# A change to a kernel

A Trainium2 kernel in raw Bass. Each change is traced through the code before it is run; then its result is given, and at the end why.

## The inputs

From the reference program:

~~~python
kernel_name = 'mk_prb_d1_jaxref_r4_1e84d6'
_drawn_inputs = setup_inputs
def setup_inputs(seed: int=0):
    np.random.seed(seed)
    _w = jnp.asarray
    def _L0_attn_setup():
        import jax, jax.numpy as jnp
        import numpy as np
        N_HEADS = 16
        HEAD_DIM = 64
        ROPE_THETA = 10000.0
        EPS = 1e-06
        def _rmsnorm(x, w):
            rms = jnp.sqrt(jnp.mean(jnp.square(x), axis=-1, keepdims=True) + EPS)
            return x / rms * w
        def _rope(x, cos, sin):
            x1, x2 = jnp.split(x, 2, axis=-1)
            return jnp.concatenate([x1 * cos - x2 * sin, x1 * sin + x2 * cos], axis=-1)
        key = jax.random.key(seed)
        ks = jax.random.split(key, 3)
        B, T, C = (2, 512, 256)
        x = jax.random.normal(ks[0], (B, T, C), dtype=jnp.float32)
        wqkv = jax.random.normal(ks[1], (3 * N_HEADS * HEAD_DIM, C), dtype=jnp.float32) * C ** (-0.5)
        wo = jax.random.normal(ks[2], (C, N_HEADS * HEAD_DIM), dtype=jnp.float32) * (N_HEADS * HEAD_DIM) ** (-0.5)
        q_norm_w = jnp.ones((HEAD_DIM,), dtype=jnp.float32)
        k_norm_w = jnp.ones((HEAD_DIM,), dtype=jnp.float32)
        return {'x': x, 'wqkv': wqkv, 'wo': wo, 'q_norm_w': q_norm_w, 'k_norm_w': k_norm_w}
    _L0_attn_in = _L0_attn_setup()
    def _L0_ffn_setup():
        import jax, jax.numpy as jnp
        import numpy as np
        B, S, H, E = (2, 2048, 256, 8)
        SCALE = 0.5
        key = jax.random.key(seed)
        k1, k2 = jax.random.split(key)
        x = jax.random.normal(k1, (B, S, H), dtype=jnp.float32)
        gate_w = jax.random.normal(k2, (E, H), dtype=jnp.float32) * 0.02
        coeff = SCALE * (1.0 + 0.05 * jnp.arange(E, dtype=jnp.float32))
        expert_w = coeff[:, None, None] * jnp.eye(H, dtype=jnp.float32)
        return {'x': x, 'gate_w': gate_w, 'expert_w': expert_w}
    _L0_ffn_in = _L0_ffn_setup()
    _d = {'L0_attn_x': _L0_attn_in['x'], 'L0_attn_wqkv': _L0_attn_in['wqkv'], 'L0_attn_wo': _L0_attn_in['wo'], 'L0_attn_q_norm_w': _L0_attn_in['q_norm_w'], 'L0_attn_k_norm_w': _L0_attn_in['k_norm_w'], 'L0_ffn_gate_w': _L0_ffn_in['gate_w'], 'L0_ffn_expert_w': _L0_ffn_in['expert_w']}
    _x0 = _d['L0_attn_x']
    _d['L0_attn_x'] = jax.random.normal(jax.random.fold_in(jax.random.key(seed), 1), (16, 512, 256), dtype=_x0.dtype)
    del _x0
    return _d
def setup_inputs(seed=0):
    import zlib
    import numpy as np
    out = dict(_drawn_inputs(seed))
    spreads = {'L0_attn_q_norm_w': (1.0, 0.6), 'L0_attn_k_norm_w': (1.0, 0.6)}
    factors = {}
    for name, (base, spread) in spreads.items():
        noise = np.random.default_rng([zlib.crc32(name.encode()), seed]).standard_normal(out[name].shape)
        drawn = base * np.exp(spread * noise) if base else spread * noise
        out[name] = jnp.asarray(drawn.astype(out[name].dtype))
    for name, factor in factors.items():
        out[name] = (out[name] * factor).astype(out[name].dtype)
    return out
~~~

## The kernel

This version passes the check below. Parts that the changes do not touch are left out, as marked.

~~~python
# ... lines 1 to 4 stand in the diff
from concourse.alu_op_type import AluOpType as ALU
ACT = mybir.ActivationFunctionType
AX = mybir.AxisListType
F32 = mybir.dt.float32
# ... lines 9 to 14 stand in the diff
HEADS_OF_PAIR = 2
PAIRS = HEADS // HEADS_OF_PAIR
SCALE = D ** -0.5
RMS_EPS = 1e-6
LN_EPS = 1e-5
# ... lines 20 to 30 stand in the diff
    def __call__(self, sem, by=1):
        self.n[sem] = self.n.get(sem, 0) + by
        return self.n[sem]
def block_program(nc, x, wqkv_t, wo_t, norm_w, rope_cos, rope_sin, expert_t, out):
    B, T, C = x.shape
    NT = T // P
    NC = C // P
# ... lines 38 to 44 stand in the diff
        def sb(name, shape, dt=F32):
            return ctx.enter_context(nc.sbuf_tensor(name, shape, dt))
# ... lines 47 to 53 stand in the diff
        nw = sb("nw", [P, 2, D])
# ... lines 55 to 67 stand in the diff
        ln_rstd = sb("ln_rstd", [P, NT])
# ... lines 69 to 75 stand in the diff
        qk_rot = sb("qk_rot", [P, NT, 2 * PW])
# ... lines 77 to 87 left out
        row_inv = sb("row_inv", [P, NT, 2, D])
# ... lines 89 to 94 stand in the diff
        ps_o = ctx.enter_context(nc.psum_tensor("ps_o", [P, 512], F32))
        s_consts_dve = sem("s_consts_dve")
        s_iota_dve = sem("s_iota_dve")
        s_pool_self = sem("s_pool_self")
# ... lines 99 to 104 left out
        s_x_free = sem("s_x_free")
# ... lines 106 to 109 left out
        s_xt_hi = sem("s_xt_hi")
        s_xt_lo = sem("s_xt_lo")
# ... lines 112 to 115 left out
        s_products = sem("s_products")
# ... lines 117 to 125 left out
        s_prob_t = sem("s_prob_t")
# ... lines 127 to 129 left out
        s_o = sem("s_o")
# ... lines 131 to 143 stand in the diff
            return u % PAIRS
        def batch_of(u):
            return u // PAIRS
        def gate_cols(u):
            return E if pair_of(u) == 0 else 0
        def tile(t):
            return slice(t * P, (t + 1) * P)
        def width(k):
# ... lines 152 to 176 stand in the diff
            cols = PAIRS * 3 * PW // 2
# ... lines 178 to 187 stand in the diff
                             (t_sin[:, :, 0, :], rope_sin)):
                sp.dma_start(dst, src).then_inc(s_consts_dve, 16)
            for n, (dst, src) in enumerate(weight_chunks()):
                if n >= 2:
# ... lines 192 to 223 stand in the diff
            def rotate(u, t):
                cos, sin, rot = [y.rearrange("p (h two d) -> p h two d", two=2, d=D // 2)
                                 for y in (qk_cos[:, t % 2, :], qk_sin[:, t % 2, :], qk_rot[:, t, :])]
                pool.wait_ge(s_products, NT * u + t + 1)
# ... lines 228 to 230 left out
            def scale(u, ts):
                pool.wait_ge(s_sums, NT * u + ts[-1] + 1)
                pool.tensor_tensor(rms_inv[:, ts[0]:ts[-1] + 1, :], ss[:, ts[0]:ts[-1] + 1, :], neg_half[:, :, :],
                                   ALU.pow).then_inc(s_pool_self, 1)
                pool.wait_ge(s_pool_self, seen(s_pool_self))
                for t in ts:
# ... lines 237 to 242 stand in the diff
                        pool.wait_ge(s_qk_t, 2 * (u + 1))
                    rotate(u + 1, 0)
                    rotate(u + 1, 1)
                    scale(u + 1, (0, 1))
                    rotate(u + 1, 2)
                    rotate(u + 1, 3)
# ... lines 249 to 254 stand in the diff
        @block.scalar
        def _(act):
# ... lines 257 to 263 stand in the diff
                n = NT * u + t
# ... lines 265 to 268 left out
                if gate:
                    act.activation(scores_g[:, t, :], ps_g[qkv_bank(u, t)][:, 0:E], ACT.Copy).then_inc(s_gate, 1)
                act.activation(v[:, u % 3, t, :], ps[:, 2 * PW:3 * PW], ACT.Copy).then_inc(s_v, 1)
            def take_qk(u):
                for n, dst in enumerate((k_t, q_t)):
                    act.wait_ge(s_qk_t, 2 * u + n + 1)
                    act.activation(dst[:, 0, :], ps_g[qk_bank(u, n)][:, :], ACT.Copy).then_inc(s_qk_hi, 1)
            def softmax(u, k):
                i, w, n = ITEMS[k], width(k), NT * u + k
                act.wait_ge(s_max, n + 1)
                for h in range(HEADS_OF_PAIR):
                    r = act.activation(prob[:, n % 2, h, 0:w], ps_s[:, h, 0:w], ACT.Exp, bias=neg_max[:, i, h:h + 1],
                                       scale=1.0, accum_out=row_sum[:, u % 2, i, h:h + 1])
                    r.then_inc(s_prob, 1)
            def take_pt(u, k):
                i, w = ITEMS[k], width(k)
                act.wait_ge(s_pt, NT * u + k + 1)
                act.activation(prob_t[:, :, 0:i + 1, tile(i)], ps_p[:, :, 0:w].rearrange("p h (j q) -> p h j q", q=P),
                               ACT.Copy).then_inc(s_prob_t, 1)
            def take_inverse(u):
                act.wait_ge(s_inv_ps, u + 1)
                if u >= 1:
                    act.wait_ge(s_o_n, u)
                act.activation(inv_t[:, :], ps_g[g_bank(u + 1, "inv")][:, :], ACT.Copy).then_inc(s_inv_t, 1)
# ... lines 293 to 299 stand in the diff
                    softmax(u, 0)
                if live(u + 1):
# ... lines 302 to 304 left out
                if live(u):
                    softmax(u, 1)
# ... lines 307 to 326 stand in the diff
        @block.tensor
        def _(pe):
            until = [(), (), ()]
            def bank(i, *released):
                for sem, n in until[i]:
                    pe.wait_ge(sem, n)
                until[i] = released
                return ps_g[i]
            def product(ps, lhs, rhs, parts):
                for c in parts:
                    for a, b in TERMS:
                        r = pe.matmul(ps, lhs(a, c), rhs(b, c), start=(c == parts[0] and (a, b) == TERMS[0]),
                                      stop=(c == parts[-1] and (a, b) == TERMS[-1]))
                return r
            def transpose_xn(b):
                pe.wait_ge(s_xn_pe, b + 1)
# ... lines 343 to 349 stand in the diff
                at = E - gate + pair_of(u) * 3 * PW
# ... lines 351 to 369 stand in the diff
                r.then_inc(s_proj, 1)
            def transpose_qk(u):
                pe.wait_ge(s_scaled, u + 1)
                for n in range(2):
                    ps = bank(qk_bank(u, n), (s_qk_lo, 2 * u + n + 1))
                    for t in range(NT):
                        r = pe.transpose(ps[:, tile(t)], qk_rot[:, t, tile(1 - n)], ident[:, :])
                    r.then_inc(s_qk_t, 1)
            def scores(u, k):
# ... lines 379 to 383 left out
                for m, (a, b) in enumerate(TERMS):
                    for h in range(HEADS_OF_PAIR):
                        rows = slice(h * D, (h + 1) * D)
                        pe.matmul(ps_s[:, h, 0:w], q_t[rows, a, tile(i)], k_t[rows, b, 0:w],
                                  start=(m == 0), stop=(m == 2))
                for h in range(HEADS_OF_PAIR):
                    r = pe.matmul(ps_s[:, h, tile(i)], ident_b[:, :], mask_b[:, :], start=False, stop=True,
                                  skip_group_check=True)
                r.then_inc(s_scores, 1)
            def transpose_probs(u, k):
                n = NT * u + k
                pe.wait_ge(s_prob, 2 * (n + 1))
                if n >= 1:
                    pe.wait_ge(s_prob_t, n)
                for h in range(HEADS_OF_PAIR):
# ... lines 399 to 414 stand in the diff
                for i in range(NT):
                    r = pe.transpose(ps[:, tile(i)], row_inv[:, i, :, :].rearrange("p h d -> p (h d)"),
# ... lines 417 to 422 stand in the diff
                    transpose_probs(u - 1, 3)
                if live(u + 1):
                    qkv(u + 1, 0)
                    qkv(u + 1, 1)
                    qkv(u + 1, 2)
# ... lines 428 to 456 stand in the diff
            for u in units:
                unit(u)
        @block.vector
        def _(dve):
            seen = Seen(dve)
            def own(r):
                r.then_inc(s_dve_self, 1)
                dve.wait_ge(s_dve_self, seen(s_dve_self))
            def row_stats(b):
# ... lines 466 to 470 left out
                for t in range(NT):
                    r = dve.bn_aggr(ln_mv[:, t, :], ln_stat[:, t, :])
                own(r)
# ... lines 474 to 492 stand in the diff
                    r = dve.max(top[:, t, :], scores_g[:, t, :])
                own(r)
                for t in range(NT):
# ... lines 496 to 504 stand in the diff
                if n >= 2:
                    dve.wait_ge(s_rot, n - 1)
                src = ps_g[qkv_bank(u, t)][:, gate:gate + 2 * PW].rearrange("p (n h d) -> p n h d", n=2, h=2)
# ... lines 508 to 510 left out
                r.then_inc(s_products, 1)
                dve.tensor_reduce(ss[:, t, :], qk_sq[:, t % 2, :, :], AX.X, ALU.add).then_inc(s_sums, 1)
            def take_qk(u):
                for n, dst in enumerate((k_t, q_t)):
                    dve.wait_ge(s_qk_hi, 2 * u + n + 1)
                    dve.tensor_tensor(dst[:, 1, :], ps_g[qk_bank(u, n)][:, :], dst[:, 0, :].bitcast(F32), ALU.subtract)\
                        .then_inc(s_qk_lo, 1)
            def row_max(u, k):
                i, w = ITEMS[k], width(k)
                dve.wait_ge(s_scores, NT * u + k + 1)
                dve.tensor_reduce(neg_max[:, i, :], ps_s[:, :, 0:w], AX.X, ALU.max, negate=True).then_inc(s_max, 1)
# ... lines 522 to 526 left out
            def normalise_o(u):
                dve.wait_ge(s_inv_t, u + 1)
                dve.wait_ge(s_o, u + 1)
                dve.tensor_tensor(o_n[:, :], ps_o[:, :], inv_t[:, :], ALU.mult).then_inc(s_o_n, 1)
            def take_o(u):
# ... lines 532 to 558 stand in the diff
                if live(u + 1):
# ... lines 560 to 562 left out
                if live(u):
# ... lines 564 to 575 stand in the diff
                    if pair_of(u) == STATS_PAIR:
# ... lines 577 to 592 stand in the diff
            own(dve.tensor_scalar(nw[:, 0, :], nw[:, 0, :], SCALE * D, None, ALU.mult))
            for table in (t_cos, t_sin):
                own(dve.tensor_copy(table[:, :, 1, :], table[:, :, 0, :]))
                for t in range(NT):
                    dve.tensor_tensor(table[:, t, :, :], table[:, t, :, :], nw[:, :, :], ALU.mult)
            for n, (dst, src) in enumerate(weight_chunks()):
                dve.wait_ge(w_loaded[n % 2], 16 * (n // 2 + 1))
                w = staged[:, (n % 2) * chunk:(n % 2) * chunk + src.free_size()]
                own(dve.tensor_copy(dst[:, 0, :], w))
# ... lines 602 to 607 stand in the diff
def rope_tables(T, half):
    f = np.float32
    expo = (np.arange(0, 2 * half, 2, dtype=f) / f(2 * half)).astype(np.float64)
    inv = (1.0 / (10000.0 ** expo).astype(f).astype(np.float64)).astype(f)
    ang = (np.arange(T, dtype=f)[:, None] * inv).astype(np.float64)
    return np.cos(ang).astype(f), np.sin(ang).astype(f)
def kernel(**inputs):
# ... lines 615 to 617 left out
    B, T, C = x.shape
# ... lines 619 to 621 left out
    wo_t = np.asarray(inputs["L0_attn_wo"]).reshape(C, PAIRS, 2 * D).transpose(2, 1, 0)
# ... lines 623 to 625 left out
    expert_t = np.asarray(inputs["L0_ffn_expert_w"]).reshape(-1, C, ncp, P).transpose(3, 2, 0, 1)
# ... lines 627 to 637 left out
    args = [nc.dram_tensor(k, a.shape, mybir.dt.from_np(a.dtype), kind="ExternalInput").ap() for k, a in arrays.items()]
    args.append(nc.dram_tensor("out", x.shape, F32, kind="ExternalOutput").ap())
# ... lines 640 to 642 left out
~~~

## The check

Each version is built for the chip and then run in the instruction-level simulator with its race detector on. The run must end, and the outputs must be finite and agree with the reference within bounds. A version can fail by a data race, a semaphore race, a deadlock, NaN or inf, wrong values, a read of memory that it has not written, or a refusal by the build. The simulator fills memory that was never written with NaN and refuses most reads of bytes that still belong to an earlier tile.

## Change 1, to the kernel above

~~~diff
--- before.py
+++ after.py
@@ -1,4 +1,5 @@
 from contextlib import ExitStack
+from functools import lru_cache
 import numpy as np
 import concourse.bass as bass
 from concourse import mybir
@@ -9,6 +10,7 @@
 F32R = mybir.dt.float32r
 BF16 = mybir.dt.bfloat16
 U32 = mybir.dt.uint32
+I32 = mybir.dt.int32
 P = 128
 HEADS = 16
 D = 64
@@ -20,11 +22,12 @@
 MASKED = -1e30
 TERMS = ((0, 0), (0, 1), (1, 0))
 ITEMS = (1, 3, 2, 0)
-USES = ("qkv0", "qkv1", "qkv2", "qkv3", "inv", "proj", "experts0", "xt0", "xt1", "kt", "qt", "experts1")
+GROUP = 2
 STATS_PAIR = 4
 NORM_PAIR = 5
 XT_PAIR = 6
 START_PAIR = 7
+CHOOSE_PAIR = 0
 class Seen:
     def __init__(self, eng):
         self.eng, self.n = eng, {}
@@ -38,7 +41,10 @@
     E = expert_t.shape[2]
     PW = 2 * D
     U = B * PAIRS
-    assert PW == P and E == PAIRS and C == 2 * P and T == 512
+    G = B // GROUP
+    GT = GROUP * NT
+    NS = GT + E - 1
+    assert PW == P and E == PAIRS and C == 2 * P and T == 512 and B % GROUP == 0 and GROUP == 2
     x_rows = x.rearrange("b (t p) c -> b p t c", p=P)
     out_rows = out.rearrange("b (t p) c -> b p t c", p=P)
     with ExitStack() as ctx:
@@ -47,7 +53,6 @@
         def sem(name):
             return ctx.enter_context(nc.semaphore(name))
         w_qkv = sb("w_qkv", [P, 2, NC, E + PAIRS * 3 * PW], F32R)
-        w_exp = sb("w_exp", [P, 2, NC, E, C], F32R)
         w_out = sb("w_out", [P, 2, PAIRS, C], F32R)
         t_cos = sb("t_cos", [P, NT, 2, D])
         t_sin = sb("t_sin", [P, NT, 2, D])
@@ -55,13 +60,17 @@
         ident = sb("ident", [P, P])
         ident_b = sb("ident_b", [P, P], BF16)
         mask_b = sb("mask_b", [P, P], BF16)
-        expert_no = sb("expert_no", [P, E])
-        expert_no_i = sb("expert_no_i", [P, E], mybir.dt.int32)
+        counts_i = sb("counts_i", [P, NS], I32)
+        tile_no = sb("tile_no", [P, NS])
+        thresholds = sb("thresholds", [P, GT])
+        tri_b = sb("tri_b", [P, P], BF16)
+        ones_b = sb("ones_b", [P, P], BF16)
+        before = sb("before", [P, E, E])
         neg_half = sb("neg_half", [P, 2, 4])
         xin = sb("xin", [P, NT, C])
-        xn = sb("xn", [P, NT, C])
-        acc = sb("acc", [P, 2, NT, C])
-        xn_t = sb("xn_t", [P, 2, 2, NC, T], F32R)
+        xn = sb("xn", [P, GROUP, NT, C])
+        acc = sb("acc", [P, 4, NT, C])
+        xn_t = sb("xn_t", [P, 2, NC, T], F32R)
         ln_stat = sb("ln_stat", [P, NT, 6])
         ln_mv = sb("ln_mv", [P, NT, 2])
         ln_ve = sb("ln_ve", [P, NT])
@@ -69,7 +78,25 @@
         top = sb("top", [P, NT, 8])
         top_i = sb("top_i", [P, NT, 8], U32)
         chosen = sb("chosen", [P, NT])
-        onehot = sb("onehot", [P, NT, E])
+        onehot = sb("onehot", [P, GT, E])
+        onehot_b = sb("onehot_b", [P, (GT + 1) * E], BF16)
+        rank = sb("rank", [P, GT + 1, E])
+        filled = sb("filled", [P, E, GT])
+        tiles_of_e = sb("tiles_of_e", [P, E])
+        earlier = sb("earlier", [P, E, E])
+        first_tile = sb("first_tile", [P, E])
+        end_tile = sb("end_tile", [P, E])
+        passed = sb("passed", [P, NS, E])
+        tile_expert = sb("tile_expert", [P, NS])
+        tile_expert_i = sb("tile_expert_i", [P, 2, NS], I32)
+        slot_of_e = sb("slot_of_e", [P, GT, E])
+        slot = sb("slot", [P, GT])
+        slot_i = sb("slot_i", [P, 2, GT], U32)
+        w_tile = sb("w_tile", [P, 2, 2, NC, C], F32R)
+        x_rows_s = sb("x_rows_s", [P, 2, C])
+        x_cols_s = sb("x_cols_s", [P, 2, 2, NC, P], F32R)
+        y_rows_s = sb("y_rows_s", [P, 2, C])
+        y_back = sb("y_back", [P, NT, C])
         scores_g = sb("scores_g", [P, NT, E])
         qk_cos = sb("qk_cos", [P, 2, 2 * PW])
         qk_sin = sb("qk_sin", [P, 2, 2 * PW])
@@ -89,6 +116,9 @@
         inv_t = sb("inv_t", [P, T])
         o_n = sb("o_n", [P, T])
         o_t = sb("o_t", [P, 2, 4, T], F32R)
+        w_dram = nc.dram_tensor("w_dram", [E, P, 2, NC, C], F32).ap()
+        x_dram = [nc.dram_tensor(f"x_dram{n}", [NS * P, C], F32).ap() for n in range(2)]
+        y_dram = [nc.dram_tensor(f"y_dram{n}", [NS * P, C], F32).ap() for n in range(2)]
         ps_g = [ctx.enter_context(nc.psum_tensor(f"ps_g{i}", [P, 512], F32)) for i in range(3)]
         ps_s = ctx.enter_context(nc.psum_tensor("ps_s", [P, 2, 512], F32))
         ps_p = ctx.enter_context(nc.psum_tensor("ps_p", [P, 2, 512], F32))
@@ -131,13 +161,33 @@
         s_o_n = sem("s_o_n")
         s_o_hi = sem("s_o_hi")
         s_o_lo = sem("s_o_lo")
+        s_onehot = sem("s_onehot")
+        s_rank = sem("s_rank")
+        s_rank_taken = sem("s_rank_taken")
+        s_slots = sem("s_slots")
+        s_x_zero = sem("s_x_zero")
+        s_zeroed = sem("s_zeroed")
+        s_scattered = sem("s_scattered")
+        s_xs_loaded = [sem(f"s_xs_loaded{i}") for i in range(2)]
+        s_w_tile = [sem(f"s_w_tile{i}") for i in range(2)]
+        s_we_loaded = [sem(f"s_we_loaded{i}") for i in range(2)]
+        s_we_split = sem("s_we_split")
+        s_we_stored = [sem(f"s_we_stored{i}") for i in range(2)]
+        s_wo_loaded = sem("s_wo_loaded")
+        s_wo_split = sem("s_wo_split")
+        s_xs_t = sem("s_xs_t")
+        s_xs_hi = sem("s_xs_hi")
+        s_xs_lo = sem("s_xs_lo")
         s_expert = sem("s_expert")
-        s_expert_added = sem("s_expert_added")
+        s_ys = sem("s_ys")
+        s_y_stored = [sem(f"s_y_stored{i}") for i in range(2)]
+        s_y_back = sem("s_y_back")
+        s_y_added = sem("s_y_added")
         s_proj = sem("s_proj")
         s_proj_added = sem("s_proj_added")
         s_out_stored = sem("s_out_stored")
         block = ctx.enter_context(nc.Block())
-        units = range(-1, U + 3)
+        units = range(-1, U + 4)
         def live(u):
             return 0 <= u < U
         def pair_of(u):
@@ -152,25 +202,67 @@
             return (ITEMS[k] + 1) * P
         def turns_x(u):
             return pair_of(u) == XT_PAIR and 0 <= batch_of(u) and batch_of(u) + 1 < B
+        def ranks_in(u):
+            return batch_of(u) // GROUP if live(u) and u % (GROUP * PAIRS) == PAIRS else None
+        def slots_in(u):
+            return ranks_in(u - 1)
+        @lru_cache(None)
+        def sorted_tiles(u):
+            found = []
+            for g in range(G):
+                for s in range(NS):
+                    if u == (U - 5 + s // 3 if g == G - 1 else g * GROUP * PAIRS + 11 + s):
+                        found.append(g * NS + s)
+            return tuple(found)
+        def back_in(u):
+            for b in range(B):
+                g, half = divmod(b, GROUP)
+                if u == (U + half if g == G - 1 else g * GROUP * PAIRS + 27 + half):
+                    return b
+            return None
+        def added_in(u):
+            if u == U + 3:
+                return B - 1
+            b = back_in(u - 1)
+            return None if b == B - 1 else b
+        def projection(u):
+            if not 3 <= u < U + 3:
+                return None
+            return divmod(u - 3, 2)
+        @lru_cache(None)
+        def uses(u):
+            found = []
+            if live(u + 1):
+                found += ["qkv0", "qkv1", "qkv2", "qkv3"]
+            tiles = sorted_tiles(u)
+            found += [f"xs{i}" for i in tiles[0:2]]
+            if live(u - 1):
+                found += ["inv"]
+            found += [f"ex{i}" for i in tiles[0:1]] + [f"xs{i}" for i in tiles[2:3]] + [f"ex{i}" for i in tiles[1:3]]
+            if live(u + 1):
+                found += ["kt", "qt"]
+            if turns_x(u):
+                found += ["xt0", "xt1"]
+            if ranks_in(u) is not None:
+                found += ["rank"]
+            if projection(u):
+                found += ["proj"]
+            return tuple(found)
+        @lru_cache(None)
+        def uses_until(u):
+            return NC if u < 0 else uses_until(u - 1) + len(uses(u - 1))
         def g_bank(u, use):
-            at = 0
-            for n in range(-1, u):
-                at += len(USES) if turns_x(n) else len(USES) - 2
-            uses = USES if turns_x(u) else [n for n in USES if n not in ("xt0", "xt1")]
-            return (at + uses.index(use)) % 3
+            return (uses_until(u) + uses(u).index(use)) % 3
         def qkv_bank(u, t):
             return g_bank(u - 1, f"qkv{t}")
         def qk_bank(u, n):
             return g_bank(u - 1, ("kt", "qt")[n])
         def xt_bank(b, c):
             return g_bank((b - 1) * PAIRS + XT_PAIR, f"xt{c}") if b else c
-        def expert_bank(u, t):
-            return g_bank(u, f"experts{t // 2}")
-        def projection(u):
-            if not 3 <= u < U + 3:
-                return None
-            group, half = divmod(u - 3, 2)
-            return group, half, g_bank(u, "proj")
+        def tile_unit(i):
+            return next(u for u in units if i in sorted_tiles(u))
+        def loads(i):
+            return 16 * (i // 2 + 1)
         chunk = 2 * P * NT * 2
         staged = prob_t[:, :, :, :].rearrange("p a t n -> p (a t n)")
         def weight_chunks():
@@ -178,10 +270,8 @@
             for c in range(NC):
                 for at, n in ((0, E + cols), (E + cols, cols)):
                     yield w_qkv[:, :, c, at:at + n], wqkv_t[:, c, at:at + n]
-            for c in range(NC):
-                yield (w_exp[:, :, c, :, :].rearrange("p a e n -> p a (e n)"),
-                       expert_t[:, c, :, :].rearrange("p e n -> p (e n)"))
-            yield (w_out[:, :, :, :].rearrange("p a h n -> p a (h n)"), wo_t.rearrange("p h n -> p (h n)"))
+        wo_raw = acc[:, 2:4, :, :].rearrange("p a t (n c) -> p (a t n) c", c=C)
+        we_raw = y_back[:, :, :].rearrange("p (n k) c -> p n k c", n=2)
         @block.sync
         def _(sp):
             for dst, src in ((xin[:, :, :], x_rows[0]), (nw[:, :, :], norm_w), (t_cos[:, :, 0, :], rope_cos),
@@ -192,32 +282,80 @@
                     sp.wait_ge(s_w_free, n - 1)
                 at = (n % 2) * chunk
                 sp.dma_start(staged[:, at:at + src.free_size()], src).then_inc(w_loaded[n % 2], 16)
-            for b in range(B + 1):
-                if 0 < b:
-                    for half in range(2):
-                        rows = slice(2 * half, 2 * half + 2)
-                        sp.wait_ge(s_proj_added, PAIRS * (b - 1) + PAIRS - 1 + half)
-                        sp.dma_start(out_rows[b - 1][:, rows, :], acc[:, (b - 1) % 2, rows, :]).then_inc(s_out_stored, 16)
-                if b + 1 < B:
+            sp.dma_start(wo_raw, wo_t).then_inc(s_wo_loaded, 16)
+            sp.wait_ge(s_x_zero, 1)
+            for n in range(2):
+                sp.dma_start(x_dram[n].rearrange("(s p) c -> p s c", p=P),
+                             xn[:, 1, 0:1, :].to_broadcast([P, NS, C])).then_inc(s_zeroed, 16)
+            for e in range(2):
+                sp.dma_start(we_raw[:, e, :, :], expert_t[:, :, e, :]).then_inc(s_we_loaded[e], 16)
+            def fetch(i):
+                g, s = divmod(i, NS)
+                if i >= 2:
+                    sp.wait_ge(s_xs_t, i - 1)
+                    sp.wait_ge(s_expert, i - 1)
+                sp.wait_ge(s_scattered, 16 * GT * (g + 1))
+                sp.dma_start(x_rows_s[:, i % 2, :], x_dram[g % 2][s * P:(s + 1) * P, :]).then_inc(s_xs_loaded[i % 2], 16)
+                sp.wait_ge(s_slots, g + 1)
+                for n in range(2):
+                    sp.wait_ge(s_we_stored[n], 16 * E // 2)
+                e = sp.value_load(tile_expert_i[0:1, g % 2, s:s + 1], min_val=0, max_val=E - 1)
+                sp.dma_start(w_tile[:, i % 2, :, :, :].rearrange("p a c n -> p (a c n)").bitcast(F32),
+                             w_dram[bass.ds(e, 1), :, :, :, :].rearrange("e p a c n -> p (e a c n)"))\
+                    .then_inc(s_w_tile[i % 2], 16)
+            def store(i):
+                g, s = divmod(i, NS)
+                sp.wait_ge(s_ys, i + 1)
+                sp.dma_start(y_dram[g % 2][s * P:(s + 1) * P, :], y_rows_s[:, i % 2, :]).then_inc(s_y_stored[i % 2], 16)
+            def unit(u):
+                if 0 <= u < E:
+                    sp.wait_ge(s_we_split, u + 1)
+                    sp.dma_start(w_dram[u], w_tile[:, u % 2, :, :, :].bitcast(F32)).then_inc(s_we_stored[u % 2], 16)
+                    if u + 2 < E:
+                        sp.dma_start(we_raw[:, u % 2, :, :], expert_t[:, :, u + 2, :]).then_inc(s_we_loaded[u % 2], 16)
+                b = batch_of(u) + 1
+                if pair_of(u) == START_PAIR and b + 1 < B:
                     sp.wait_ge(s_x_free, b + 1)
                     sp.dma_start(xin[:, :, :], x_rows[b + 1]).then_inc(s_x_loaded, 16)
-            sp.wait_ge(s_out_stored, 16 * 2 * B)
+                if u == E:
+                    fetch(0)
+                    fetch(1)
+                for i in sorted_tiles(u):
+                    store(i)
+                    if i + 2 < G * NS:
+                        fetch(i + 2)
+                b = added_in(u)
+                if b is not None:
+                    sp.wait_ge(s_y_added, b + 1)
+                    sp.dma_start(out_rows[b], acc[:, b % 4, :, :]).then_inc(s_out_stored, 16)
+            for u in units:
+                unit(u)
+            sp.wait_ge(s_out_stored, 16 * B)
         @block.gpsimd
         def _(pool):
             seen = Seen(pool)
             pool.memset(ident[:, :], 0.0)
             pool.memset(ident_b[:, :], 0.0)
             pool.memset(mask_b[:, :], 0.0)
+            pool.memset(tri_b[:, :], 0.0)
+            pool.memset(ones_b[:, :], 1.0)
+            pool.memset(before[:, :, :], 0.0)
+            pool.memset(onehot_b[:, GT * E:], 0.0)
+            pool.memset(xn[:, 1, 0, :], 0.0).then_inc(s_x_zero, 1)
             pool.memset(neg_half[:, :, :], -0.5)
             pool.memset(qk_sq[:, :, :, D:D + 1], D * RMS_EPS)
-            pool.iota(expert_no_i[:, :], [[1, E]], base=0, channel_multiplier=0).then_inc(s_pool_self, 1)
+            pool.iota(counts_i[:, :], [[1, NS]], base=0, channel_multiplier=0).then_inc(s_pool_self, 1)
             pool.wait_ge(s_pool_self, seen(s_pool_self))
             for m in (ident, ident_b):
                 pool.affine_select(out=m[:, :], in_=m[:, :], compare_op=ALU.not_equal, fill=1.0,
                                    base=0, pattern=[[-1, P]], channel_multiplier=1)
             pool.affine_select(out=mask_b[:, :], in_=mask_b[:, :], compare_op=ALU.is_ge, fill=MASKED,
+                               base=0, pattern=[[-1, P]], channel_multiplier=1)
+            pool.affine_select(out=tri_b[:, :], in_=tri_b[:, :], compare_op=ALU.is_ge, fill=1.0,
                                base=0, pattern=[[-1, P]], channel_multiplier=1).then_inc(s_masks_pe, 1)
-            pool.tensor_copy(expert_no[:, :], expert_no_i[:, :]).then_inc(s_iota_dve, 1)
+            pool.affine_select(out=before[:, :, :], in_=before[:, :, :], compare_op=ALU.is_ge, fill=1.0,
+                               base=0, pattern=[[-1, E], [1, E]], channel_multiplier=0)
+            pool.tensor_copy(tile_no[:, :], counts_i[:, :]).then_inc(s_iota_dve, 1)
             def row_deviations(b):
                 pool.wait_ge(s_var_pool, b + 1)
                 pool.tensor_tensor(ln_rstd[:, :], ln_ve[:, :], neg_half[:, 0, :], ALU.pow).then_inc(s_rstd_dve, 1)
@@ -237,6 +375,23 @@
                     rot = qk_rot[:, t, :].rearrange("p (n d) -> p n d", d=D)
                     r = pool.tensor_tensor(rot, rot, rms_inv[:, t, :].unsqueeze(2).to_broadcast([P, 4, D]), ALU.mult)
                 return r
+            def scatter_rows(g):
+                pool.wait_ge(s_slots, g + 1)
+                if g == 0:
+                    pool.wait_ge(s_zeroed, 32)
+                for t in range(GT):
+                    pool.indirect_dma_start(x_dram[g % 2], bass.IndirectOffsetOnAxis(ap=slot_i[:, g % 2, t:t + 1], axis=0),
+                                            xn[:, t // NT, t % NT, :], None).then_inc(s_scattered, 16)
+            def gather_rows(b):
+                g, half = divmod(b, GROUP)
+                for n in range(2):
+                    pool.wait_ge(s_y_stored[n], 16 * ((NS * (g + 1) + 1 - n) // 2))
+                if b >= 1:
+                    pool.wait_ge(s_y_added, b)
+                for t in range(NT):
+                    at = slot_i[:, g % 2, half * NT + t:half * NT + t + 1]
+                    pool.indirect_dma_start(y_back[:, t, :], None, y_dram[g % 2],
+                                            bass.IndirectOffsetOnAxis(ap=at, axis=0)).then_inc(s_y_back, 16)
             def unit(u):
                 if live(u + 1):
                     if u >= 0:
@@ -249,6 +404,10 @@
                     scale(u + 1, (2, 3)).then_inc(s_scaled, 1)
                 if live(u) and pair_of(u) == STATS_PAIR and batch_of(u) + 1 < B:
                     row_deviations(batch_of(u) + 1)
+                if slots_in(u) is not None:
+                    scatter_rows(slots_in(u))
+                if back_in(u) is not None:
+                    gather_rows(back_in(u))
             row_deviations(0)
             for u in units:
                 unit(u)
@@ -257,7 +416,7 @@
             def take_xt(b):
                 for c in range(NC):
                     act.wait_ge(s_xt, NC * b + c + 1)
-                    act.activation(xn_t[:, b % 2, 0, c, :], ps_g[xt_bank(b, c)][:, :], ACT.Copy).then_inc(s_xt_hi, 1)
+                    act.activation(xn_t[:, 0, c, :], ps_g[xt_bank(b, c)][:, :], ACT.Copy).then_inc(s_xt_hi, 1)
             def take_qkv(u, t):
                 gate = gate_cols(u)
                 ps = ps_g[qkv_bank(u, t)][:, gate:]
@@ -293,7 +452,17 @@
             def take_o(u):
                 act.wait_ge(s_o_n, u + 1)
                 act.activation(o_t[:, 0, u % 4, :], o_n[:, :], ACT.Copy).then_inc(s_o_hi, 1)
+            def take_xs(u, i):
+                act.wait_ge(s_xs_t, i + 1)
+                act.activation(x_cols_s[:, i % 2, 0, :, :].rearrange("p c t -> p (c t)"), ps_g[g_bank(u, f"xs{i}")][:, 0:C],
+                               ACT.Copy).then_inc(s_xs_hi, 1)
+            def take_ys(u, i):
+                act.wait_ge(s_expert, i + 1)
+                if i >= 2:
+                    act.wait_ge(s_y_stored[i % 2], loads(i - 2))
+                act.activation(y_rows_s[:, i % 2, :], ps_g[g_bank(u, f"ex{i}")][:, 0:C], ACT.Copy).then_inc(s_ys, 1)
             def unit(u):
+                tiles = sorted_tiles(u)
                 if live(u - 1):
                     take_pt(u - 1, 3)
                 if live(u):
@@ -307,20 +476,32 @@
                     take_pt(u, 0)
                 if live(u + 1):
                     take_qkv(u + 1, 3)
+                for i in tiles[0:2]:
+                    take_xs(u, i)
+                if live(u):
+                    softmax(u, 2)
                 if live(u - 1):
                     take_inverse(u - 1)
                 if live(u):
-                    softmax(u, 2)
                     take_pt(u, 1)
                 if live(u - 1):
                     take_o(u - 1)
+                for i in tiles[0:1]:
+                    take_ys(u, i)
+                for i in tiles[2:3]:
+                    take_xs(u, i)
+                for i in tiles[1:2]:
+                    take_ys(u, i)
                 if live(u):
                     softmax(u, 3)
-                    take_pt(u, 2)
+                for i in tiles[2:3]:
+                    take_ys(u, i)
+                if live(u + 1):
+                    take_qk(u + 1)
                 if turns_x(u):
                     take_xt(batch_of(u) + 1)
-                if live(u + 1):
-                    take_qk(u + 1)
+                if live(u):
+                    take_pt(u, 2)
             take_xt(0)
             for u in units:
                 unit(u)
@@ -343,7 +524,7 @@
                 for c in range(NC):
                     ps = bank(xt_bank(b, c), (s_xt_lo, NC * b + c + 1))
                     for t in range(NT):
-                        r = pe.transpose(ps[:, tile(t)], xn[:, t, tile(c)], ident[:, :])
+                        r = pe.transpose(ps[:, tile(t)], xn[:, b % GROUP, t, tile(c)], ident[:, :])
                     r.then_inc(s_xt, 1)
             def qkv(u, t):
                 b, gate = batch_of(u), gate_cols(u)
@@ -351,19 +532,33 @@
                 if pair_of(u) == 0 and t == 0:
                     pe.wait_ge(s_xt_lo, NC * (b + 1))
                 n = NT * u + t
-                product(bank(qkv_bank(u, t), (s_products, n + 1))[:, 0:gate + 3 * PW], lambda a, c: xn_t[:, b % 2, a, c, tile(t)],
+                product(bank(qkv_bank(u, t), (s_products, n + 1))[:, 0:gate + 3 * PW], lambda a, c: xn_t[:, a, c, tile(t)],
                         lambda w, c: w_qkv[:, w, c, at:at + gate + 3 * PW], range(NC)).then_inc(s_qkv, 1)
-            def experts(u, ts):
-                b = batch_of(u)
-                ps = bank(expert_bank(u, ts[0]), (s_expert_added, NT * u + ts[-1] + 1))
-                for t in ts:
-                    r = product(ps[:, (t % 2) * C:(t % 2 + 1) * C], lambda a, c: xn_t[:, b % 2, a, c, tile(t)],
-                                lambda w, c: w_exp[:, w, c, pair_of(u), :], range(NC))
-                r.then_inc(s_expert, 1)
+            def transpose_xs(u, i):
+                pe.wait_ge(s_xs_loaded[i % 2], loads(i))
+                ps = bank(g_bank(u, f"xs{i}"), (s_xs_lo, i + 1))
+                for c in range(NC):
+                    r = pe.transpose(ps[:, tile(c)], x_rows_s[:, i % 2, tile(c)], ident[:, :])
+                r.then_inc(s_xs_t, 1)
+            def expert(u, i):
+                pe.wait_ge(s_xs_lo, i + 1)
+                pe.wait_ge(s_w_tile[i % 2], loads(i))
+                product(bank(g_bank(u, f"ex{i}"), (s_ys, i + 1))[:, 0:C], lambda a, c: x_cols_s[:, i % 2, a, c, :],
+                        lambda w, c: w_tile[:, i % 2, w, c, :], range(NC)).then_inc(s_expert, 1)
+            def ranks(u):
+                g, n = ranks_in(u), (GT + 1) * E
+                pe.wait_ge(s_onehot, GROUP * (g + 1))
+                ps = bank(g_bank(u, "rank"), (s_rank_taken, g + 1))
+                pe.matmul(ps[:, 0:n], tri_b[:, :], onehot_b[:, :], start=True, stop=False, skip_group_check=True)
+                for back in range(1, GT + 1):
+                    r = pe.matmul(ps[:, back * E:n], ones_b[:, :], onehot_b[:, 0:n - back * E], start=False,
+                                  stop=(back == GT), skip_group_check=True)
+                r.then_inc(s_rank, 1)
             def project(u):
-                group, half, i = projection(u)
+                group, half = projection(u)
                 pe.wait_ge(s_o_lo, 2 * group + 2)
-                ps = bank(i, (s_proj_added, u - 2))
+                pe.wait_ge(s_wo_split, pair_of(2 * group) + 2)
+                ps = bank(g_bank(u, "proj"), (s_proj_added, u - 2))
                 for t in (2 * half, 2 * half + 1):
                     r = product(ps[:, (t % 2) * C:(t % 2 + 1) * C], lambda a, n: o_t[:, a, (2 * group + n) % 4, tile(t)],
                                 lambda w, n: w_out[:, w, pair_of(2 * group + n), :], range(2))
@@ -399,16 +594,18 @@
                     for j in range(ITEMS[k] + 1):
                         r = pe.transpose(ps_p[:, h, tile(j)], prob[:, n % 2, h, tile(j)], ident[:, :])
                 r.then_inc(s_pt, 1)
-            def values(u):
-                pe.wait_ge(s_prob_t, NT * (u + 1))
-                if u >= 1:
-                    pe.wait_ge(s_o_n, u)
-                for j in range(NT):
+            def values(u, js):
+                if js[0] == 0:
+                    pe.wait_ge(s_prob_t, NT * (u + 1))
+                    if u >= 1:
+                        pe.wait_ge(s_o_n, u)
+                for j in js:
                     for h in range(HEADS_OF_PAIR):
                         rows = slice(h * D, (h + 1) * D)
                         r = pe.matmul(ps_o[rows, j * P:], v[:, u % 3, j, rows], prob_t[:, h, j, j * P:],
                                       start=(j == 0), stop=(j == NT - 1), skip_group_check=True)
-                r.then_inc(s_o, 1)
+                if js[-1] == NT - 1:
+                    r.then_inc(s_o, 1)
             def transpose_inverse(u):
                 pe.wait_ge(s_inv, u + 1)
                 ps = bank(g_bank(u + 1, "inv"), (s_inv_t, u + 1))
@@ -417,6 +614,7 @@
                                      ident[:, :])
                 r.then_inc(s_inv_ps, 1)
             def unit(u):
+                tiles = sorted_tiles(u)
                 if live(u):
                     scores(u, 0)
                 if live(u - 1):
@@ -428,29 +626,38 @@
                 if live(u):
                     scores(u, 1)
                 if live(u - 1):
-                    values(u - 1)
+                    values(u - 1, (0, 1))
                 if live(u):
                     transpose_probs(u, 0)
                 if live(u + 1):
                     qkv(u + 1, 3)
-                if live(u - 1):
-                    transpose_inverse(u - 1)
+                for i in tiles[0:2]:
+                    transpose_xs(u, i)
                 if live(u):
                     scores(u, 2)
                     transpose_probs(u, 1)
+                if live(u - 1):
+                    values(u - 1, (2, 3))
+                    transpose_inverse(u - 1)
+                for i in tiles[0:1]:
+                    expert(u, i)
+                for i in tiles[2:3]:
+                    transpose_xs(u, i)
+                for i in tiles[1:2]:
+                    expert(u, i)
+                if live(u):
+                    scores(u, 3)
+                    transpose_probs(u, 2)
+                for i in tiles[2:3]:
+                    expert(u, i)
+                if live(u + 1):
+                    transpose_qk(u + 1)
+                if turns_x(u):
+                    transpose_xn(batch_of(u) + 1)
+                if ranks_in(u) is not None:
+                    ranks(u)
                 if projection(u):
                     project(u)
-                if live(u):
-                    experts(u, (0, 1))
-                if live(u):
-                    scores(u, 3)
-                    transpose_probs(u, 2)
-                if turns_x(u):
-                    transpose_xn(batch_of(u) + 1)
-                if live(u + 1):
-                    transpose_qk(u + 1)
-                if live(u):
-                    experts(u, (2, 3))
             pe.wait_ge(s_masks_pe, 1)
             transpose_xn(0)
             pe.wait_ge(s_weights_pe, 1)
@@ -474,19 +681,23 @@
                 dve.tensor_scalar(ln_ve[:, :], ln_mv[:, :, 1], LN_EPS, None, ALU.add).then_inc(s_var_pool, 1)
             def normalise_x(b):
                 dve.wait_ge(s_rstd_dve, b + 1)
+                if b == 1:
+                    dve.wait_ge(s_zeroed, 32)
+                if b >= GROUP:
+                    dve.wait_ge(s_scattered, 16 * GT * (b // GROUP))
                 for t in range(NT):
-                    r = dve.tensor_scalar(xn[:, t, :], xin[:, t, :], ln_mv[:, t, 0:1], ln_rstd[:, t:t + 1],
+                    r = dve.tensor_scalar(xn[:, b % GROUP, t, :], xin[:, t, :], ln_mv[:, t, 0:1], ln_rstd[:, t:t + 1],
                                           ALU.subtract, ALU.mult)
                 r.then_inc(s_xn_pe, 1)
             def take_xt(b):
                 for c in range(NC):
                     dve.wait_ge(s_xt_hi, NC * b + c + 1)
-                    dve.tensor_tensor(xn_t[:, b % 2, 1, c, :], ps_g[xt_bank(b, c)][:, :],
-                                      xn_t[:, b % 2, 0, c, :].bitcast(F32), ALU.subtract).then_inc(s_xt_lo, 1)
+                    dve.tensor_tensor(xn_t[:, 1, c, :], ps_g[xt_bank(b, c)][:, :],
+                                      xn_t[:, 0, c, :].bitcast(F32), ALU.subtract).then_inc(s_xt_lo, 1)
             def start_rows(b):
-                if b >= 2:
-                    dve.wait_ge(s_out_stored, 16 * 2 * (b - 1))
-                dve.tensor_tensor(acc[:, b % 2, :, :], xin[:, :, :], xn[:, :, :], ALU.add).then_inc(s_x_free, 1)
+                if b >= 4:
+                    dve.wait_ge(s_out_stored, 16 * (b - 3))
+                dve.tensor_tensor(acc[:, b % 4, :, :], xin[:, :, :], xn[:, b % GROUP, :, :], ALU.add).then_inc(s_x_free, 1)
             def choose(b):
                 dve.wait_ge(s_gate, NT * (b + 1))
                 for t in range(NT):
@@ -496,9 +707,57 @@
                     r = dve.max_index(top_i[:, t, :], top[:, t, :], scores_g[:, t, :])
                 own(r)
                 own(dve.tensor_copy(chosen[:, :], top_i[:, :, 0]))
+                at = b % GROUP * NT
                 for t in range(NT):
-                    r = dve.tensor_scalar(onehot[:, t, :], expert_no[:, :], chosen[:, t:t + 1], None, ALU.is_equal)
+                    r = dve.tensor_scalar(onehot[:, at + t, :], tile_no[:, 0:E], chosen[:, t:t + 1], None, ALU.is_equal)
                 own(r)
+                dve.tensor_copy(onehot_b[:, at * E:(at + NT) * E], onehot[:, at:at + NT, :].rearrange("p t e -> p (t e)"))\
+                    .then_inc(s_onehot, 1)
+            def take_rank(u):
+                g = ranks_in(u)
+                dve.wait_ge(s_rank, g + 1)
+                dve.tensor_copy(rank[:, :, :].rearrange("p t e -> p (t e)"), ps_g[g_bank(u, "rank")][:, 0:(GT + 1) * E])\
+                    .then_inc(s_rank_taken, 1)
+            def find_slots(g):
+                dve.wait_ge(s_rank_taken, g + 1)
+                own(dve.tensor_tensor(filled[:, :, :], rank[:, GT, :].unsqueeze(2).to_broadcast([P, E, GT]),
+                                      thresholds[:, :].unsqueeze(1).to_broadcast([P, E, GT]), ALU.is_gt))
+                own(dve.tensor_reduce(tiles_of_e[:, :], filled[:, :, :], AX.X, ALU.add))
+                own(dve.tensor_tensor(earlier[:, :, :], before[:, :, :], tiles_of_e[:, :].unsqueeze(1).to_broadcast([P, E, E]),
+                                      ALU.mult))
+                own(dve.tensor_reduce(first_tile[:, :], earlier[:, :, :], AX.X, ALU.add))
+                own(dve.tensor_tensor(end_tile[:, :], first_tile[:, :], tiles_of_e[:, :], ALU.add))
+                own(dve.tensor_tensor(passed[:, :, :], tile_no[:, :].unsqueeze(2).to_broadcast([P, NS, E]),
+                                      end_tile[:, :].unsqueeze(1).to_broadcast([P, NS, E]), ALU.is_ge))
+                own(dve.tensor_reduce(tile_expert[:, :], passed[:, :, :], AX.X, ALU.add))
+                own(dve.tensor_scalar(tile_expert[:, :], tile_expert[:, :], float(E - 1), None, ALU.min))
+                dve.tensor_copy(tile_expert_i[:, g % 2, :], tile_expert[:, :])
+                own(dve.scalar_tensor_tensor(slot_of_e[:, :, :], first_tile[:, :].unsqueeze(1).to_broadcast([P, GT, E]),
+                                             float(P), rank[:, 0:GT, :], ALU.mult, ALU.add))
+                own(dve.tensor_tensor(slot_of_e[:, :, :], slot_of_e[:, :, :], onehot[:, :, :], ALU.mult))
+                own(dve.tensor_reduce(slot[:, :], slot_of_e[:, :, :], AX.X, ALU.add))
+                dve.tensor_copy(slot_i[:, g % 2, :], slot[:, :]).then_inc(s_slots, 1)
+            def take_xs(u, i):
+                dve.wait_ge(s_xs_hi, i + 1)
+                dve.tensor_tensor(x_cols_s[:, i % 2, 1, :, :].rearrange("p c t -> p (c t)"),
+                                  ps_g[g_bank(u, f"xs{i}")][:, 0:C],
+                                  x_cols_s[:, i % 2, 0, :, :].rearrange("p c t -> p (c t)").bitcast(F32), ALU.subtract)\
+                    .then_inc(s_xs_lo, 1)
+            def add_experts(b):
+                dve.wait_ge(s_y_back, 16 * NT * (b + 1))
+                dve.wait_ge(s_proj_added, PAIRS * (b + 1))
+                dve.tensor_tensor(acc[:, b % 4, :, :], acc[:, b % 4, :, :], y_back[:, :, :], ALU.add).then_inc(s_y_added, 1)
+            def split_weights(n):
+                dve.wait_ge(s_wo_loaded, 16)
+                own(dve.tensor_copy(w_out[:, 0, n, :], wo_raw[:, n, :]))
+                dve.tensor_tensor(w_out[:, 1, n, :], wo_raw[:, n, :], w_out[:, 0, n, :].bitcast(F32), ALU.subtract)\
+                    .then_inc(s_wo_split, 1)
+                dve.wait_ge(s_we_loaded[n % 2], loads(n))
+                if n >= 2:
+                    dve.wait_ge(s_we_stored[n % 2], loads(n - 2))
+                own(dve.tensor_copy(w_tile[:, n % 2, 0, :, :], we_raw[:, n % 2, :, :]))
+                dve.tensor_tensor(w_tile[:, n % 2, 1, :, :], we_raw[:, n % 2, :, :], w_tile[:, n % 2, 0, :, :].bitcast(F32),
+                                  ALU.subtract).then_inc(s_we_split, 1)
             def rope_products(u, t):
                 n, gate = NT * u + t, gate_cols(u)
                 dve.wait_ge(s_v, n + 1)
@@ -532,27 +791,20 @@
                 dve.wait_ge(s_o_hi, u + 1)
                 dve.tensor_tensor(o_t[:, 1, u % 4, :], o_n[:, :], o_t[:, 0, u % 4, :].bitcast(F32), ALU.subtract)\
                     .then_inc(s_o_lo, 1)
-            def take_experts(u, ts):
-                b = batch_of(u)
-                dve.wait_ge(s_expert, 2 * u + ts[0] // 2 + 1)
-                if projection(u):
-                    dve.wait_ge(s_proj_added, u - 2)
-                for t in ts:
-                    dve.scalar_tensor_tensor(acc[:, b % 2, t, :], ps_g[expert_bank(u, t)][:, (t % 2) * C:(t % 2 + 1) * C],
-                                             onehot[:, t, pair_of(u):pair_of(u) + 1], acc[:, b % 2, t, :],
-                                             ALU.mult, ALU.add).then_inc(s_expert_added, 1)
             def take_projection(u):
-                group, half, i = projection(u)
-                b = batch_of(2 * group)
+                group, half = projection(u)
+                b, i = batch_of(2 * group), g_bank(u, "proj")
                 rows = slice(2 * half, 2 * half + 2)
                 dve.wait_ge(s_proj, u - 2)
-                dve.tensor_tensor(acc[:, b % 2, rows, :], ps_g[i][:, :].rearrange("p (t c) -> p t c", c=C),
-                                  acc[:, b % 2, rows, :], ALU.add).then_inc(s_proj_added, 1)
+                dve.tensor_tensor(acc[:, b % 4, rows, :], ps_g[i][:, :].rearrange("p (t c) -> p t c", c=C),
+                                  acc[:, b % 4, rows, :], ALU.add).then_inc(s_proj_added, 1)
             def unit(u):
+                tiles = sorted_tiles(u)
                 if live(u):
                     row_max(u, 0)
+                if projection(u - 1):
+                    take_projection(u - 1)
                 if live(u - 1):
-                    take_experts(u - 1, (2, 3))
                     invert_sums(u - 1)
                 if pair_of(u) == START_PAIR and batch_of(u) + 1 < B:
                     start_rows(batch_of(u) + 1)
@@ -564,12 +816,12 @@
                     row_max(u, 1)
                 if live(u + 1):
                     rope_products(u + 1, 3)
+                for i in tiles[0:2]:
+                    take_xs(u, i)
                 if live(u):
                     row_max(u, 2)
-                    if pair_of(u) == 0:
+                    if pair_of(u) == CHOOSE_PAIR:
                         choose(batch_of(u))
-                if projection(u):
-                    take_projection(u)
                 if live(u - 1):
                     normalise_o(u - 1)
                 if live(u) and batch_of(u) + 1 < B:
@@ -577,16 +829,24 @@
                         row_stats(batch_of(u) + 1)
                     if pair_of(u) == NORM_PAIR:
                         normalise_x(batch_of(u) + 1)
-                if live(u):
-                    take_experts(u, (0, 1))
+                if slots_in(u) is not None:
+                    find_slots(slots_in(u))
+                for i in tiles[2:3]:
+                    take_xs(u, i)
                 if live(u):
                     row_max(u, 3)
+                if live(u + 1):
+                    take_qk(u + 1)
+                if turns_x(u):
+                    take_xt(batch_of(u) + 1)
+                if ranks_in(u) is not None:
+                    take_rank(u)
                 if live(u - 1):
                     take_o(u - 1)
-                if turns_x(u):
-                    take_xt(batch_of(u) + 1)
-                if live(u + 1):
-                    take_qk(u + 1)
+                if 0 <= u < E:
+                    split_weights(u)
+                if added_in(u) is not None:
+                    add_experts(added_in(u))
             dve.wait_ge(s_consts_dve, 64)
             row_stats(0)
             normalise_x(0)
@@ -602,6 +862,7 @@
                 dve.tensor_tensor(dst[:, 1, :], w, dst[:, 0, :].bitcast(F32), ALU.subtract).then_inc(s_w_free, 1)
             dve.drain().then_inc(s_weights_pe, 1)
             dve.wait_ge(s_iota_dve, 1)
+            dve.tensor_scalar(thresholds[:, :], tile_no[:, 0:GT], float(P), None, ALU.mult)
             take_xt(0)
             for u in units:
                 unit(u)
~~~

### Trace

1. Hunks, in order.
- Imports, `I32`, `GROUP = 2`, `CHOOSE_PAIR`; `G = 8`, `GT = 8`, `NS = 15`, `U = 128`.
- SBUF: `w_exp` goes; `xn` gets 2 slots, `acc` 4, `xn_t` 1; routing buffers, `w_tile`, `x_rows_s`, `x_cols_s`, `y_rows_s`, `y_back` arrive. DRAM: `w_dram`, `x_dram`, `y_dram`.
- New semaphores; `units` runs to `U + 3`; schedule helpers; `g_bank` is rebuilt on `uses`.
- `wo_raw` aliases `acc[:, 2:4]`, `we_raw` aliases `y_back`.
- SP: zero fill, `fetch`, `store`, weight stores, one output DMA per batch.
- Pool: constants, `scatter_rows`, `gather_rows`.
- ACT: `take_xs`, `take_ys`, new order.
- PE: `transpose_xs`, `expert`, `ranks`, split `values`, new order.
- DVE: `find_slots`, `split_weights`, `add_experts`, `take_projection(u - 1)`.

2. Schedule. `ranks_in(u)` fires at u = 16g+8, `slots_in` at 16g+9. Sorted tiles of group g < 7 sit at 16g+11 to 16g+25; group 7 has three per unit at 123 to 127. `back_in`: 16g+27 and 16g+28, last 128 and 129. `added_in`: one unit later, batch 15 at 131.

3. SBUF space per partition. Removed: `w_exp` 32 KiB, half of `xn_t` 8 KiB. Added: `xn` 4, `acc` 8, `w_tile` 8, `x_rows_s` 2, `x_cols_s` 4, `y_rows_s` 2, `y_back` 4 KiB, and about 3 KiB of small tiles. About 35 KiB in, 40 KiB out: the total shrinks.

4. PSUM banks. `uses(u)` lists qkv, xs, inv, ex, xs, ex, kt, qt, xt, rank, proj; PE's `unit` calls `bank()` in that same order. Does a release wait on something behind it? In unit 123, `qkv0..3, xs, xs, inv`: the second xs waits for `s_products` of qkv2 and inv waits for that of qkv3; both are issued on DVE before `take_xs`. `proj` is last, its bank returns at qkv2 of the next unit, and `take_projection(u - 1)` is second in DVE's unit, needing only `s_proj`. No cycle there.

5. Bank readers. ACT `take_xs` reads the xs bank, DVE waits `s_xs_hi`, and the bank is released by `s_xs_lo`. The ex bank has ACT alone, released by `s_ys`. In `ranks`, the first matmul has `start=True` over columns 0:72 and the rest add into subsets of these; `onehot_b[:, GT * E:]` is set by Pool's memset.

6. `s_scattered`. Eight DMAs per group; SP's `fetch` and `normalise_x` wait for `16 * GT * (g + 1)` = 128, 256, the full total. Can group 1's increments fill 128? `scatter_rows(1)` waits `s_slots >= 2`, from `find_slots(1)` in unit 25, after `normalise_x(2)` waited for 128 in unit 13. That orders them.

7. Slot semaphores. `s_xs_loaded[i % 2]` and `s_w_tile[i % 2]`: `fetch(i)` waits `s_xs_t` and `s_expert >= i - 1`, which follow PE's waits at `loads(i - 2)`. `s_y_stored[i % 2]`: `store(i)` waits `s_ys >= i + 1`, and `take_ys` waited `loads(i - 2)`. `s_we_loaded`: the reload follows `s_we_split >= u + 1`. `s_we_stored`: `split_weights(n)` waits `loads(n - 2)` before raising `s_we_split`. One DMA in flight per semaphore in each case.

8. `gather_rows` thresholds. For g = 0: 16·8 = 128 on n = 0 (tiles 0, 2, …, 14) and 16·7 = 112 on n = 1. Tile 16 belongs to group 1 at unit 28, and its `take_ys` first waits `loads(14)` = 128; tile 15's waits `loads(13)` = 112. Later increments come only after those totals. For b = 1 the same values are waited again on Pool, already observed. `s_y_back`: `pool.wait_ge(s_y_added, b)` keeps batch b's gathers behind `add_experts(b - 1)`.

9. `s_out_stored`. SP issues one store per batch on a single semaphore: `sp.wait_ge(s_y_added, b + 1)` then `dma_start(out_rows[b], ...).then_inc(s_out_stored, 16)`. Batch 0 is stored in unit 28, batch 1 in unit 29. SP never waits on `s_out_stored` between them. The reader is `start_rows(b)`: `dve.wait_ge(s_out_stored, 16 * (b - 3))`. `start_rows(4)` runs at u = 31 (pair 7, batch 3) and waits for 16.

10. Is store 1 issued only after that wait or after store 0 completes? Store 1 needs `s_y_added >= 2`, raised in DVE unit 29, two units before the wait. Nothing on that chain observes `s_out_stored`: `gather_rows(1)` waits `s_y_added >= 1`, which precedes store 0. So both stores can be in flight when DVE waits for 16. The Trainium skill, "DMA: Bandwidth & Descriptors", states that completion is not FIFO per issuing engine and that with two DMAs in flight on one semaphore the later one's increments can fill the count. The value 16 can thus be met by store 1, or by a mix, while store 0 still reads `acc[:, 0]`, which `start_rows(4)` overwrites.

11. Does an indirect chain prove store 0 done? SP's later `fetch` and `store` DMAs use other semaphores. The same skill page says a strongly ordered increment covers only earlier writes of that one DMA engine; nothing that `start_rows(4)` follows waits for a DMA that SP issued after store 0. The removed wait, `16 * 2 * (b - 1)`, counted every store issued so far, since batch b-1's stores needed projections that followed it; the new wait counts half of them. The pattern repeats: `start_rows(6)` at u = 47 waits for 48 with stores 2 and 3 (units 44, 45) both issued. Odd batches are sound: `start_rows(5)` at u = 39 waits for 32, the full total.

12. Earlier aliases. `wo_raw` is read by `split_weights(0..7)` in units 0 to 7 and `acc[:, 2]` is written by `start_rows(2)` in unit 15 on DVE; `project` waits on `s_wo_split` and `s_proj_added` is waited downstream only by PE, while DVE's many `own` waits lie between. `y_back` as `we_raw`: gathers in unit 27 follow `s_y_stored`, which chains back through `fetch` and `s_we_stored >= 64`. `xn[:, 1, 0]` zeros: `s_x_zero`, then `s_zeroed >= 32` before `normalise_x(1)`.

13. Single-slot `xn_t`. `take_xt(b + 1)` in unit 8b+6 follows `s_xt`, raised by `transpose_xn` after `qkv(8b + 7, 3)` in PE's same unit; matmuls complete in program order, per the Trainium skill, "PSUM — Partial Sum Buffer". `before` and `tile_no` reach DVE behind `s_iota_dve`; `thresholds` is first read in unit 9. The lines for the `scores` and `invert_sums` waits are partly left out and are not judged.

14. Values. Slots are `first_tile * 128 + rank`, at most 15·128 rows, unique per token. Unused rows of `x_dram` hold zeros or older finite rows, and every tile is stored before the gather. `acc` gains `y_back` after `s_proj_added >= 8(b + 1)`; for b = 15 that is 128, reached by `take_projection(130)` in unit 131 ahead of `add_experts`.

15. Weighing. No deadlock, space or value fault turned up in the printed lines. The structural fault is the `s_out_stored` wait for 16 in `start_rows(4)`, which either of two unordered stores can meet; the overwrite of `acc[:, 0]` is its consequence and comes after it. A builder refusal of the new DMA forms remains possible but is not shown. The forecast is a semaphore race at unit 31.

Verdict before the run: it fails with a semaphore race (chance of passing: 17 in 100).

### Result

The version failed with a semaphore race.

~~~text
SemaphoreRace: DVE (I-33696) waits for semaphore $168 s_out_stored >= 16, which can be met by SP (I-528) (incremented it to 16) and also by SP (I-553) (incremented it to 32): on hardware the wait may pass after either.
~~~

## Trying a fix

Steps 9 to 11 found this: the 16 and 32 in the message are `s_out_stored` after SP's stores of batches 0 and 1, and DVE's wait is `start_rows(4)`. Even batches must count both stores of the earlier group; odd batches already do, so one line suffices.

~~~diff
--- before.py
+++ after.py
@@ -697,5 +697,5 @@
             def start_rows(b):
                 if b >= 4:
-                    dve.wait_ge(s_out_stored, 16 * (b - 3))
+                    dve.wait_ge(s_out_stored, 16 * GROUP * (b // GROUP - 1))
                 dve.tensor_tensor(acc[:, b % 4, :, :], xin[:, :, :], xn[:, b % GROUP, :, :], ALU.add).then_inc(s_x_free, 1)
             def choose(b):
~~~

Batches 4 and 5 now wait for 32, 6 and 7 for 64, up to 192 for 14 and 15: each time every store issued so far. Store 2 needs `add_experts(2)` in unit 44, after the waits in units 31 and 39. Store 1 is issued in unit 29, so unit 31 cannot deadlock on it. No semaphore or space is added. The remaining risk is a later fault, chiefly in the denser last group, that the stop hid. Chance of passing: 85 in 100.

The patched version failed with a data race.

~~~text
RaceCondition: Single-core race (core 0)
READ(acc) without proper synchronization with prior op WRITE(acc) which is DVE instruction #3720, but this READ is only synchronized with DVE instructions through #3719.
Prior Instruction I-38740 : DVE TensorTensor wait:S[s_proj]>=126 out=[dt.float32@acc_set+3584:[[4096, 128], [1, 512]]] in=[dt.float32@ps_g2_set:[[512, 128], [1, 512]], dt.float32@acc_set+3584:[[4096, 128], [1, 512]]] op=AluOpType.add  update:S[s_proj_added]++1
Current Instruction I-38747 : DVE TensorTensor wait:S[s_proj]>=128 out=[dt.float32@acc_set+3584:[[4096, 128], [1, 512]]] in=[dt.float32@ps_g1_set:[[512, 128], [1, 512]], dt.float32@acc_set+3584:[[4096, 128], [1, 512]]] op=AluOpType.add  update:S[s_proj_added]++1
~~~

### A second try, on top of the first

The first fault is gone: the run reached the last units, and a fault it hid now shows, out of the first patch's reach. Both instructions are `take_projection` adding into `acc[:, 3, 2:4]`. The wait for 126 is `take_projection(128)` in unit 129, the wait for 128 is `take_projection(130)` in unit 131. No DVE `own` lies between them after the last live unit. `project(130)` needs `s_o_lo` 128, from `take_o(127)` in unit 128, likely the #3719, and its bank was released by `inv` three uses back, so `s_proj` proves nothing of #3720. The change extended the projection tail without the experts' waits. `take_projection(127)` and `(129)` share rows likewise. A wait on `s_proj_added` inside `take_projection` covers every pair.

~~~diff
--- before.py
+++ after.py
@@ -797,4 +797,6 @@
                 rows = slice(2 * half, 2 * half + 2)
                 dve.wait_ge(s_proj, u - 2)
+                if u > 3:
+                    dve.wait_ge(s_proj_added, u - 3)
                 dve.tensor_tensor(acc[:, b % 4, rows, :], ps_g[i][:, :].rearrange("p (t c) -> p t c", c=C),
                                   acc[:, b % 4, rows, :], ALU.add).then_inc(s_proj_added, 1)
~~~

`take_projection(u)` raises `s_proj_added` to u - 2, so u - 3 counts exactly the earlier projection adds, all ahead of it in DVE's own queue: no deadlock and no uncounted increment. For unit 131 it waits for 127, which includes the 126th. `add_experts(15)` already waits for 128. What remains is the final gather, the last add and store, and the comparison of values, which no run has reached; their printed waits and arithmetic look sound. Chance of passing: 86 in 100.

The patched version passed the check.

The pass confirms both waits in the simulator; it was not run on a chip. The patch cures both faults but orders more than needed: `start_rows(4)` also waits for store 1, which reads another `acc` slot, and u - 3 covers the other half's rows.

Correction: neither a longer projection tail nor the loss of the experts' waits uncovered the pair. The range `3 <= u < U + 3` is unchanged, the removed waits in `take_experts` ended at 125, and `take_projection(u - 1)` moved the add behind `take_o`. `take_projection(127)`, ahead of `take_o(127)`, was already ordered before `(129)`.

## Why change 1 failed

The first rule is the Trainium skill's, "DMA: Bandwidth & Descriptors": with two DMAs in flight on one semaphore, the later one's increments can fill the count. A chip is exposed too: `start_rows(4)` may overwrite `acc[:, 0]` while store 0 still reads it (not run). Before the change, `16 * 2 * (b - 1)` counted every store that could have been issued.

The second rule is from "VectorE: DVE Perf Modes": program order does not make a same-engine read after a write safe, and the measured stale reads went away with a semaphore or with one intervening DVE op. Here each add reads the rows that an earlier add wrote. `add_experts(14)` and `take_projection(129)` stand between the two adds of the message, so a stale read on a chip is not shown for this pair; the race detector asks for the semaphore.

Before the change, `take_projection(u)` stood ahead of `take_o(u - 1)` in the same unit. The `s_o_lo` that `project(130)` waits for therefore followed `take_projection(128)` too. Moving that add to the next unit put it after `take_o(127)`, so the same wait no longer covers it.

The trace in hindsight. The forecast was right about the first fault. Steps 9 and 10 decided it: stores in units 28 and 29, a wait for 16 in unit 31.

In step 11, "the new wait counts half of them" holds at `start_rows(4)` alone: `start_rows(6)` counts three stores of four, and the odd batches count all.

Step 12 is false in "`s_proj_added` is waited downstream only by PE": `add_experts` on DVE waits `s_proj_added >= PAIRS * (b + 1)`.

The trace missed the second fault. Step 4 judged the move to `take_projection(u - 1)` for deadlock alone, and step 14 followed `take_projection(130)` to unit 131 without asking what orders it after `take_projection(128)`.

Step 13 left the `scores` and `invert_sums` waits unjudged for left-out lines. The result settles step 15's doubt: the build accepted the new DMA forms, and the patched version passed.

To carry over. When a change reschedules DMAs that share one completion semaphore, list for each wait the DMAs that can already be issued: the value must equal their full total, or every increment that it leaves out must be ordered after the wait or after the increments that it counts. Otherwise each in-flight buffer needs its own semaphore. When it moves an instruction on one engine, ask which later waits covered its write only because of its old place, the drained last units included.
